# A change to a kernel

A Trainium2 kernel in raw Bass. Each change is traced through the code before it is run; then its result is given, and at the end why.

## The inputs

From the reference program:

~~~python
kernel_name = 'mk_gnn_resnorm_d4_gnn_r32_20a787'
~~~

The reference program's inputs, by name, type and shape:

~~~text
x: float32 [6250, 64]
src: int32 [100000]
dst: int32 [100000]
edge_attr_32: float32 [100000, 32]
edge_type_2: int32 [100000]
L0_gnn_relation_emb: float32 [2, 64]
L0_gnn_att_w: float32 [128, 1]
L0_gnn_att_b: float32 [1]
L0_gnn_W_w: float32 [64, 64]
L0_gnn_W_b: float32 [64]
L1_gnn_W_std: float32 [64, 64]
L1_gnn_a_src_std: float32 [64]
L1_gnn_a_dst_std: float32 [64]
L1_gnn_b_std: float32 [64]
L1_gnn_W_skip: float32 [128, 64]
L1_gnn_a_src_skip: float32 [64]
L1_gnn_a_dst_skip: float32 [64]
L1_gnn_b_skip: float32 [64]
L2_gnn_Wq: float32 [64, 64]
L2_gnn_bq: float32 [64]
L2_gnn_Wk: float32 [64, 64]
L2_gnn_bk: float32 [64]
L2_gnn_Wf: float32 [64, 64]
L2_gnn_bf: float32 [64]
L3_gnn_Wq: float32 [3, 64, 64]
L3_gnn_Wk: float32 [3, 64, 64]
L3_gnn_Wv: float32 [3, 64, 64]
L3_gnn_Wo: float32 [3, 64, 64]
L3_gnn_We: float32 [3, 32, 4]
L3_gnn_Wem: float32 [3, 160, 32]
L3_gnn_bem: float32 [3, 32]
L3_gnn_gn: float32 [3, 64]
L3_gnn_bn: float32 [3, 64]
L3_gnn_ge: float32 [3, 32]
L3_gnn_be: float32 [3, 32]
~~~

## The kernel

This version passes the check below. Parts that the changes do not touch are left out, as marked.

~~~python
from contextlib import ExitStack, contextmanager
import math
import numpy as np
import concourse.bass as bass
from concourse import mybir
F32 = mybir.dt.float32
I32 = mybir.dt.int32
BF16 = mybir.dt.bfloat16
ALU = mybir.AluOpType
ACT = mybir.ActivationFunctionType
AX = mybir.AxisListType
P = 128
N, E, D, DE, NH = 6250, 100000, 64, 32, 4
C = -(-N // P)
NP = P * C
K = 28
CHUNKS = 28
KT = K * CHUNKS
EP = P * KT
LOOPS = CHUNKS // 2
BIG = 1.0e30
REP = 4
# ... lines 23 to 70 left out
    def signals(self, names, pairs="", prefix=""):
# ... lines 72 to 74 left out
    def sbuf(self, name, shape, dtype=F32):
        return self.ctx.enter_context(scratch(self.nc, name, shape, dtype))
# ... lines 77 to 84 left out
def phase(nc):
    with ExitStack() as ctx:
# ... lines 87 to 89 left out
        with nc.Block(no_gpsimd_drain=True) as block:
            @block.gpsimd
            def _(gp):
                gp.dma_reset()
                for first, last in runs(h.num for h in s.sems):
                    gp.sem_clear(range(first, last + 1))
# ... lines 96 to 99 left out
def edge_rows(dram):
    return dram[0:EP, :].rearrange("(p k) w -> p k w", p=P)
def edge_rows_after(dram, n):
    return dram[n:EP + n, :].rearrange("(p k) w -> p k w", p=P)
def offset(ap):
    return bass.IndirectOffsetOnAxis(ap=ap, axis=0)
def bc(ap, n):
    return ap.unsqueeze(len(ap.shape)).to_broadcast([*ap.shape, n])
def mid(ap, n):
    return ap.unsqueeze(1).to_broadcast([ap.shape[0], n, ap.shape[1]])
def flat(ap):
    return ap.rearrange("p a b -> p (a b)")
# ... lines 112 to 118 left out
    return (work, later), (halves, dict(pairs=[P, 2, K, P]))
def start(nc, g, a):
    with phase(nc) as ph:
        tables, hots = start_tiles()
        work, later = ph.shared("work", *tables)
        halves, pairs = ph.shared("hots", *hots)
        later.update(pairs)
        later["b_rows"] = ph.sbuf("b_rows", [P, 2, K, D])[:]
        banks = ph.psum("banks", [P, 8, 512])[:]
        ph.now = ph.block(drained=False)
        ready = prepare(nc, g, a, ph, banks, work, halves, later["b_rows"])
# ... lines 130 to 136 stand in the diff
    lo_f, hi_f, work = (x[:, 0:KT] for x in (lo_f, hi_f, work))
    lo_hot, hi_hot, iota_w = (halves[n].bitcast(BF16) for n in "lo_hot hi_hot iota_w".split())
    iota_i = ph.sbuf("iota_i", [P, P], I32)
# ... lines 140 to 146 left out
    zeros = ph.sbuf("zeros", [P, 1568])
    empty = ph.sbuf("empty", [1, 72])
    count = ph.sbuf("count", [P, C])
    nonempty = ph.sbuf("nonempty", [P, C])
    sums = ph.sbuf("sums", [P, 4, C])
# ... lines 152 to 160 stand in the diff
    def _(sp):
        sp.dma_start(dst_i, a["dst_ext"]).then_inc(s["dst_loaded"], 16)
        sp.dma_start(src_i, a["src_pad"]).then_inc(s["loaded"], 16)
        sp.dma_start(typ_i, a["type_pad"]).then_inc(s["loaded"], 16)
        sp.dma_start(g.x[:], node_rows(a["x_pad"])).then_inc(s["loaded"], 16)
        sp.dma_start(gat_wT[:], a["gat_wT"]).then_inc(s["loaded"], 16)
        sp.dma_start(gat_a[:], a["gat_a"]).then_inc(s["loaded"], 16)
        sp.dma_start(g.gat_w[:, 0, 0:D], a["gat_w_skip"]).then_inc(s["loaded"], 16)
# ... lines 169 to 174 stand in the diff
        act.dma_start(g.d_b64[0:EP, :].rearrange("(p k) w -> p (k w)", p=P).rearrange("p (r x) -> p r x", x=1568),
                      mid(zeros[:], KT * D // 1568)).then_inc(s["b_zeroed"], 16)
        for r in range(REP):
            act.dma_start(g.d_acc[r][0:2 * NP, :].rearrange("(p k) w -> p (k w)", p=P)
                          .rearrange("p (r x) -> p r x", x=1568),
                          mid(zeros[:], 2 * C * D // 1568)).then_inc(s["acc_zeroed"], 16)
            act.dma_start(g.d_acc[r][2 * NP:, :], zeros[:, 0:D]).then_inc(s["acc_zeroed"], 16)
        act.dma_start(g.d_b1[0:EP, :].rearrange("(p k) w -> p (k w)", p=P), zeros[:, 0:KT]).then_inc(s["zeroed"], 16)
        n = 1
        for d in (g.d_b1, g.d_b64, g.d_b96):
            act.dma_start(d[EP:EP + 2 * K, :], zeros[0:2 * K, 0:d.shape[1]]).then_inc(s["zeroed"], 16)
            n += 1
        for d in (g.d_e66, g.d_e72):
            w = d.shape[1]
            act.dma_start(d[EP + 1:, :], zeros[:, 0:w]).then_inc(s["zeroed"], 16)
# ... lines 190 to 195 left out
    def _(gp):
# ... lines 197 to 202 left out
        for k in range(K):
            gp.indirect_dma_start(b_rows[:, 0, k, :], None, g.d_x[:, :],
                                  offset(dst_i[:, 1 + k:2 + k])).then_inc(s["first_rows"], 16)
        gp.wait_ge(s["first_rows"], 16 * K)
    @block.vector
    def _(v):
        link = Link(v, s["dve_link"])
# ... lines 210 to 212 left out
        nc.vector.memset(zeros[:], 0.0).then_inc(s["zeros_set"], 1)
# ... lines 214 to 224 left out
        with v.Fori(0, LOOPS) as t:
            for b in range(2):
                cols = bass.ds((2 * t + b) * K, K)
                v.wait_ge(s["onehot_used"][b], t + 1)
                nc.vector.tensor_tensor(lo_hot[:, b], iota_w[:], mid(lo_b[:, cols], P), ALU.is_equal)
                nc.vector.tensor_tensor(hi_hot[:, b], iota_w[:, 0:C, :], mid(hi_b[:, cols], C),
                                        ALU.is_equal).then_inc(s["onehot_ready"][b], 1)
# ... lines 232 to 242 left out
        nc.vector.tensor_copy(sums[:, 0], count[:]).then_inc(s["ready"], 1)
# ... lines 244 to 255 left out
        nc.vector.tensor_copy(g.idx_first[:], sums[:, 3]).then_inc(s["firsts_ready"], 1)
# ... lines 257 to 260 left out
        def table_row(out, ids, lo, lo_f, hi_f):
            link(nc.vector.tensor_scalar(lo, ids, P - 1, None, ALU.bitwise_and))
            link(nc.vector.tensor_tensor(hi_f, ids, lo, ALU.subtract))
            link(nc.vector.tensor_scalar(lo_f, lo, float(C), None, ALU.mult))
            link(nc.vector.scalar_tensor_tensor(out, hi_f, 1.0 / P, lo_f, ALU.mult, ALU.add))
        v.wait_ge(s["loaded"], 16 * LOADS)
# ... lines 267 to 281 stand in the diff
        link(nc.vector.tensor_scalar(g.cut[:], g.same[:, 0:KT], -1.0, BIG, ALU.add, ALU.mult))
        link(nc.vector.tensor_tensor(work[:], dst_f[:, 2:KT + 2], dst_f[:, 1:KT + 1], ALU.is_equal))
        link(nc.vector.scalar_tensor_tensor(work[:], work[:], 4.0 * EP, kpos[:], ALU.mult, ALU.add))
        link(nc.vector.tensor_reduce(bnd[:, 0:1], work[:], AX.X, ALU.min))
# ... lines 286 to 288 left out
        link(nc.vector.tensor_tensor(bnd[:, 3:4], bnd[:, 0:1], bnd[:, 2:3], ALU.subtract))
# ... lines 290 to 293 left out
        nc.vector.tensor_scalar(bnd[:, 5:6], bnd[:, 4:5], -1.0, BIG, ALU.add, ALU.mult).then_inc(s["ready"], 1)
# ... lines 295 to 299 left out
    def _(pe):
        for b in range(2):
            pe.sem_inc(s["onehot_used"][b], 1)
        pe.wait_ge(s["dve_link"], 1)
        nc.tensor.matmul(ps_hist[:, 0:C], zero_hot[:], zero_hot[:, 0:C], start=True, stop=False)
        with pe.Fori(0, LOOPS) as t:
            for b in range(2):
                pe.wait_ge(s["onehot_ready"][b], t + 1)
                for k in range(K):
                    mm = nc.tensor.matmul(ps_hist[:, 0:C], lo_hot[:, b, :, k], hi_hot[:, b, :, k],
                                          start=False, stop=False)
                mm.then_inc(s["onehot_used"][b], 1)
        nc.tensor.matmul(ps_hist[:, 0:C], zero_hot[:], zero_hot[:, 0:C],
                         start=False, stop=True).then_inc(s["hist_done"], 1)
# ... lines 314 to 319 stand in the diff
                         start=True, stop=True)
        nc.tensor.matmul(ps_w[:, 0:2], gat_wT[:, 0:2 * D], gat_a[:, 0:2], start=True, stop=True)
# ... lines 322 to 324 left out
def layer0_edges(nc, g, a, ph, banks, tiles, ready):
    BANK = 8
    SG = [(k, min(k + BANK, K)) for k in range(0, K, BANK)]
    KG = [(k, k + 4) for k in range(0, K, 4)]
    SG_BANKS = len(SG)
# ... lines 330 to 333 left out
    b_rows, pairs, earlier, sums = (tiles[n] for n in "b_rows pairs earlier sums".split())
    b_f = ph.sbuf("b_f", [P, 2, D, K])
    key_f = ph.sbuf("key_f", [P, 2, K])
# ... lines 337 to 345 left out
    dot = ph.sbuf("dot", [P, C])
    prime = ph.sbuf("prime", [1, 2 * REP])
    ps_key, ps_sum, ps_same = (banks[:, 0], banks[:, 1]), banks[:, 2:2 + SG_BANKS], (banks[:, 6], banks[:, 7])
# ... lines 349 to 353 left out
    def _(sp):
        sp.dma_start(relw[:], a["rel_rows"].partition_broadcast(P)).then_inc(s["loaded"], 16)
        sp.dma_start(att_b[:], a["att_b"].partition_broadcast(P)).then_inc(s["loaded"], 16)
        sp.wait_ge(s["x_spread"], 16 * C)
        with sp.Fori(0, LOOPS) as t:
            for b in range(2):
                cols = bass.ds((2 * t + b) * K, K)
# ... lines 361 to 363 left out
    def _(v):
# ... lines 365 to 382 left out
        with v.Fori(0, LOOPS) as t:
            for b in range(2):
                chunk = 2 * t + b
                link = Link(v, s["dve_link"], chunk * LINKS)
                cols = bass.ds(chunk * K, K)
# ... lines 388 to 397 left out
                first = b_f[:, b, :, 0]
                link(nc.vector.scalar_tensor_tensor(first, g.seed[:, 0:D], g.same[:, bass.ds(chunk * K, 1)], first,
                                                    ALU.mult, ALU.add))
                for f0, f1 in SPREAD:
                    part = flat(b_f[:, b, f0:f1, :])
# ... lines 403 to 419 left out
                nc.vector.tensor_copy(idx[:, b], idx_f[:]).then_inc(s["idx_ready"][b], 1)
                assert link.n == LINKS, link.n
    @block.tensor
    def _(pe):
        for b in range(2):
            pe.sem_inc(s["pairs_used"][b], 1)
        with pe.Fori(0, LOOPS) as t:
            for b in range(2):
                chunk = 2 * t + b
                pe.wait_ge(s["keys_f"], chunk + 1)
                for i, (k0, k1) in enumerate(KG):
                    if i >= 2:
                        pe.wait_ge(s["pairs_ready"], len(KG) * chunk + i - 1)
                    for k in range(k0, k1):
                        mm = nc.tensor.matmul(ps_key[i % 2][:, (k - k0) * P:(k - k0 + 1) * P],
# ... lines 435 to 440 left out
                for i, (k0, k1) in enumerate(SG):
                    for k in range(k0, k1):
                        mm = nc.tensor.matmul(ps_sum[:, i, (k - k0) * D:(k - k0 + 1) * D],
# ... lines 444 to 448 left out
        act.sem_inc(s["b_turned"], 1)
# ... lines 450 to 470 left out
    def _(gp):
# ... lines 472 to 475 left out
        gp.wait_ge(ready["firsts_ready"], 1)
        gp.wait_ge(ready["loaded"], 16 * 7)
# ... lines 478 to 480 left out
        gp.wait_ge(ready["acc_zeroed"], 16 * 2 * REP)
        with gp.Fori(0, LOOPS) as t:
            for b in range(2):
                chunk = 2 * t + b
                gp.wait_ge(s["idx_ready"][b], t + 1)
                gp.wait_ge(s["sums_copied"], chunk + 2)
                for k in range(K):
# ... lines 488 to 492 left out
                    gp.sem_inc(s["pool_steps"], 1)
                    gp.indirect_dma_start(g.d_acc[r][:, :], offset(idx[:, b, k:k + 1]), sums[:, b, k, :], None,
                                          compute_op=ALU.add).then_inc(added[b][r], 16)
        for r in range(REP):
            for b in range(2):
                gp.wait_ge(added[b][r], 16 * (PER * LOOPS + 1))
        gp.wait_ge(s["x_spread"], 16 * C)
NG = 7
GC = C // NG
GROUPS = [(j * GC, (j + 1) * GC) for j in range(NG)]
COLS = {"gat": 4}
PICKED = max(COLS.values())
SETS = 7
SET = C // SETS
assert SETS * SET == C
def edge_tiles(kind, update=False, clear=None, **_):
    X = COLS.get(kind, 0)
    H = NH if kind == "multi" else 1
    R = D + 2 * H
    TW = {"gat": D + 2, "dot": 2 * D, "multi": 2 * D + DE if update else 2 * D}[kind]
    BW = {"gat": 1, "dot": D, "multi": D + DE if update else D}[kind]
    EW = DE if kind == "multi" else 1
    tiles = dict(b_rows=[P, K, BW], b_f=[P, 2, BW, K], values=[P, 2, R, K], state=[P, 2, K, R],
                 prod=[P, K, D if kind != "gat" else 1], e_rows=[P, 2, K, EW],
# ... lines 517 to 523 stand in the diff
    FZ = D + H
    R = FZ + H
    table = {"gat": g.d_t66, "dot": g.d_t128, "multi": g.d_t160 if update else g.d_t128}[kind]
    TW = table.shape[1]
    v0 = TW - D if kind != "gat" else 0
    k0 = TW - 2 * D
    spread = {"gat": g.d_b1, "dot": g.d_b64, "multi": g.d_b96 if update else g.d_b64}[kind]
    BW = spread.shape[1]
    seed0 = D + 1 if kind == "gat" else 0
    states = g.d_e72 if kind == "multi" else g.d_e66
    multi = kind == "multi"
# ... lines 535 to 549 left out
    LINES = [(k, k + K // 4) for k in range(0, K, K // 4)]
    X = COLS.get(kind, 0)
    KG = K - X
# ... lines 553 to 559 stand in the diff
        tiles[n] for n in "b_rows b_f values state prod e_rows e_T pre sq zeros".split())
    idx = ph.sbuf("idx", [P, 2, K], I32)
    given = ph.sbuf("given", [P, FZ])
    maxima = ph.sbuf("maxima", [P, H, K + 1])
# ... lines 564 to 566 left out
    stat = ph.sbuf("stat", [P, 2, K])
    w_em = ph.sbuf("w_em", [P, P if update else 1])
    w_e = ph.sbuf("w_e", [P, 16])
# ... lines 570 to 582 stand in the diff
    weights = ps_w[:, 0:H * K].rearrange("p (h k) -> p h k", k=K)
    keep_z = ps_w[:, H * K:2 * H * K].rearrange("p (h k) -> p h k", k=K)
    keep = flat(ps_keep)[:, 0:(H * FR if multi else FR) * K].rearrange("p (f k) -> p f k", k=K)
    def e_columns(b, q):
        return e_rows[:, b, 4 * q:4 * q + 4, :].rearrange("p k f -> p (k f)")
    block = ph.now
    def pairs(eng, body):
        with eng.Fori(0, LOOPS - 1 if X else LOOPS) as t:
            for b in range(2):
                body(t, b, True)
# ... lines 593 to 598 stand in the diff
            sp.dma_start(w_e[:], a["w_e"]).then_inc(s["loaded"], 16)
# ... lines 600 to 605 stand in the diff
        for c in range(2):
# ... lines 607 to 628 stand in the diff
        if update:
            sp.wait_ge(s["e_stored"][0], 16 * (LOOPS + 1))
            sp.dma_start(e_rows[:, 0], edge_rows(g.d_edge)[:, 0:K, :]).then_inc(s["e_loaded"][0], 16)
    @block.gpsimd
    def _(gp):
        def gather(t, b, columns):
            gp.wait_ge(s["rows_used"][b], t + 1)
            gp.wait_ge(s["idx_ready"][b], t + 1)
            gp.sem_inc(s["pool_steps"], 1)
            for k in range(columns):
                gp.indirect_dma_start(rows[:, b, k, :], None, table[:, :],
                                      offset(idx[:, b, k:k + 1])).then_inc(s["gathered"][b], 16)
# ... lines 641 to 646 left out
        gp.wait_ge(ready["spread_done"], 16 * C)
        gp.wait_ge(ready["seeded"], 16)
        gp.wait_ge(s["gathered"][0], 16 * (KG * LOOPS + X))
        gp.wait_ge(s["gathered"][1], 16 * KG * LOOPS)
    @block.scalar
    def _(act):
        def turn_e(n):
            for half, (q0, q1) in enumerate(HALVES):
                act.wait_ge(s["e_turned"], 2 * n + half + 1)
                nc.scalar.copy(flat(e_T[:, q0:q1, :]), ps_eT[:, 0:(q1 - q0) * P]).then_inc(s["e_copied"], 1)
        def widen_mask(start):
            nc.scalar.copy(same_w[:, :, 1:], mid(g.same[:, bass.ds(start + 1, K - 1)], MR)).then_inc(s["mask_ready"], 1)
        def turn_b(chunk, b):
            act.wait_ge(s["b_loaded"], 16 * (chunk + 1))
            nc.scalar.copy(b_f[:, b], b_rows[:].rearrange("p k f -> p f k")).then_inc(s["b_turned"], 1)
        for b in range(2):
# ... lines 663 to 675 stand in the diff
            turn_b(b, b)
        if update:
            turn_e(0)
        def one(t, b, more):
            chunk = 2 * t + b
            cols = bass.ds(chunk * K, K)
            act.wait_ge(s["spread_done"], (PARTS + 1) * (chunk + 1))
            widen_mask((chunk + 1) * K)
            if multi and not update:
                turn_e(chunk)
            if update:
                act.wait_ge(s["pre_ready"], chunk + 1)
                nc.scalar.activation(flat(pre[:]), flat(pre[:]), ACT.Gelu_apprx_tanh).then_inc(s["gelu_done"], 1)
                act.wait_ge(s["centred"], chunk + 1)
                nc.scalar.activation(flat(sq[:]), flat(pre[:]), ACT.Square).then_inc(s["squared"], 1)
                act.wait_ge(s["var_ready"], chunk + 1)
                nc.scalar.activation(stat[:, 1], stat[:, 1], ACT.Sqrt).then_inc(s["rooted"], 1)
                turn_e(2 * chunk + 1)
                act.wait_ge(s["e_ready"][b], t + 1)
                act.dma_start(edge_rows(g.d_edge)[:, cols, :], e_rows[:, b]).then_inc(s["e_stored"][b], 16)
            act.wait_ge(s["logits_done"], chunk + 1)
            nc.scalar.activation(weights, factors[:, 1], ACT.Exp)
            if multi:
                nc.scalar.activation(keep_z[:, :, 1:], factors[:, 0, :, 1:], ACT.Exp)
            nc.scalar.activation(first_f[:], factors[:, 0, :, 0], ACT.Exp).then_inc(s["exps_done"], 1)
            for h in range(H):
                wide = nc.scalar.activation(keep[:, h * FR:(h + 1) * FR, 1:], mid(factors[:, 0, h, 1:], FR), ACT.Exp)
            wide.then_inc(s["factors_wide"], 1)
            if update:
                turn_e(2 * chunk + 2)
            act.wait_ge(s["spread_done"], (PARTS + 1) * (chunk + 1) + 1)
            turn_b(chunk + 2, b)
            act.wait_ge(s["stored"][b], 16 * (t + 1))
            act.wait_ge(s["states_done"], chunk + 1)
            nc.scalar.copy(state[:, b], values[:, b].rearrange("p f k -> p k f")).then_inc(s["states_turned"], 1)
            act.wait_ge(s["states_turned"], chunk + 3)
            act.dma_start(edge_rows(states)[:, cols, :], state[:, b]).then_inc(s["stored"][b], 16)
        pairs(act, one)
        for b in range(2):
            act.wait_ge(s["stored"][b], 16 * (LOOPS + 1))
            if update:
# ... lines 717 to 744 stand in the diff
        def turn(n, b):
            for half, (q0, q1) in enumerate(HALVES):
                if half:
                    pe.wait_ge(s["e_copied"], 2 * n + 1)
                for q in range(q0, q1):
                    mm = nc.tensor.transpose(ps_eT[:, (q - q0) * P:(q - q0 + 1) * P],
                                             e_columns(b, q), g.ident[:])
                mm.then_inc(s["e_turned"], 1)
        def old_product(chunk, b, round_, again=True):
            pe.wait_ge(s["e_loaded"][b], 16 * (round_ + 1))
# ... lines 755 to 757 left out
            for q in range(G4):
                if q % 4 == 0:
                    pe.wait_ge(s["e_copied"], 4 * chunk + q // 4 + 1)
                mm = nc.tensor.matmul(ps_em[:, q // 4, (q % 4) * P:(q % 4 + 1) * P], e_T[:, q, :],
                                      w_em[:], start=True, stop=True)
            mm.then_inc(s["e_product"], 1)
        if update:
            old_product(0, 0, 0, False)
        with pe.Fori(0, LOOPS) as t:
            for b in range(2):
                chunk = 2 * t + b
                if update:
                    pe.wait_ge(s["e_product"], chunk + 1)
                    pe.wait_ge(s["e_ready"][b], t + 1)
                    turn(2 * chunk + 1, b)
                else:
                    pe.wait_ge(s["e_loaded"][b], 16 * (t + 1))
                    turn(chunk, b)
                pe.wait_ge(s["we_read"], chunk + 1)
                for q in range(G4):
                    if q % 4 == 0:
                        pe.wait_ge(s["e_copied"], 2 * (turns * chunk + turns - 1) + q // 4 + 1)
                    mm = nc.tensor.matmul(ps_we[:, q * 16:(q + 1) * 16], e_T[:, q, :], w_e[:],
                                          start=True, stop=True)
                mm.then_inc(s["we_product"], 1)
                if update:
                    old_product(chunk + 1, 1 - b, t + b)
    LINKS = {"gat": 6, "dot": 7, "multi": 13 if update else 6}[kind] + (2 if X else 0)
    @block.vector
    def _(v):
        for b in range(2):
            nc.vector.tensor_copy(idx[:, b], g.src[:, b * K:b * K + K]).then_inc(s["idx_ready"][b], 1)
# ... lines 790 to 806 stand in the diff
            nc.vector.memset(zeros[:], 0.0).then_inc(s["zeros_set"], 1)
        nc.vector.memset(maxima[:], -BIG)
        nc.vector.memset(values[:, 1], 0.0)
        nc.vector.memset(keep[:, :, 0:1], 0.0)
        if multi:
            nc.vector.memset(keep_z[:, :, 0:1], 0.0)
        nc.vector.memset(same_w[:, :, 0:1], 0.0).then_inc(s["state_init"], 1)
        for b in range(2):
            v.sem_inc(s["states_turned"], 1)
        v.sem_inc(s["we_read"], 1)
# ... lines 817 to 819 left out
        def spread_part(chunk, b, start, i, before):
            if i == 0:
                v.wait_ge(s["b_turned"], chunk + 1)
                first = b_f[:, b, :, 0]
                nc.vector.scalar_tensor_tensor(first, before, g.same[:, bass.ds(start, 1)], first,
                                               ALU.mult, ALU.add).then_inc(s["spread_done"], 1)
                v.wait_ge(s["spread_done"], (PARTS + 1) * chunk + 1)
                v.wait_ge(s["mask_ready"], chunk + 1)
# ... lines 828 to 842 stand in the diff
            G, B, V = rows[:, b], b_f[:, b].rearrange("p f k -> p k f"), values[:, b]
            cut_c = g.cut[:, bass.ds(chunk * K, K)]
            def spread_next(i):
# ... lines 846 to 856 stand in the diff
                    last = nc.vector.tensor_tensor(pre[:, q0:q1], G[:, q0:q1, 0:DE], B[:, q0:q1, D:D + DE], ALU.add)
                    if i == 1:
# ... lines 859 to 861 left out
                nc.vector.tensor_tensor(flat(pre[:]), flat(pre[:]),
# ... lines 863 to 885 left out
                nc.vector.tensor_tensor(e[:, H2:], pre[:, H2:], mid(gs[:, 1], K - H2), ALU.add).then_inc(s["e_ready"][b], 1)
# ... lines 887 to 913 left out
            nc.vector.tensor_tensor(factors[:, 0], factors[:, 0], maxima[:, :, 1:], ALU.subtract).then_inc(s["logits_done"], 1)
# ... lines 915 to 923 left out
            nc.vector.tensor_tensor(V[:, 0:D, :].rearrange("p (h d) k -> p h d k", h=H),
                                    G[:, :, v0:v0 + D].rearrange("p k (h d) -> p h d k", h=H),
                                    weights.unsqueeze(2).to_broadcast([P, H, HF, K]),
                                    ALU.mult).then_inc(s["rows_used"][b], 1)
# ... lines 928 to 932 left out
            v.wait_ge(s["rows_used"][b], t + 2)
            link(nc.vector.tensor_tensor(V[:, 0:FZ, 0], V[:, 0:FZ, 0], given[:], ALU.add))
            v.wait_ge(s["factors_wide"], chunk + 1)
            if multi:
                nc.vector.tensor_tensor_scan(flat(V[:, D:FZ, :]), flat(keep_z), flat(V[:, D:FZ, :]), 0.0,
                                             ALU.mult, ALU.add)
            for f0, f1, m in SCANS:
                last = nc.vector.tensor_tensor_scan(flat(V[:, f0:f1, :]), flat(keep[:, m:m + f1 - f0, :]),
                                                    flat(V[:, f0:f1, :]), 0.0, ALU.mult, ALU.add)
            last.then_inc(s["states_done"], 1)
            v.wait_ge(s["states_done"], chunk + 1)
# ... lines 944 to 956 stand in the diff
        v.wait_ge(s["tail_saved"], 1)
PART_BUFS = 4
TURNS = ((0, 4), (4, GC))
assert C == NG * GC and GC <= 8
def node_tiles(kind, width=D, extra=False, w_o=None, out_w=0, out=None, **_):
    R = D + 2 * (NH if kind == "multi" else 1)
    summing = kind == "sum"
    tiles = dict(agg=[P, C, D], part=[P, PART_BUFS if summing else 1, 2, REP, GC * D if summing else 1],
# ... lines 965 to 970 left out
def nodes(nc, g, ph, banks, turned, tiles, kind, rows=None, bias=None, gelu=False, renew=False, w_o=None, h_norm=None, copy=None,
          store=None,
          width=D, weights=None, from_sbuf=False, extra=False, out_w=0, out=None, tables=(),
          spread=None, seed=None):
    H = NH if kind == "multi" else 1
    FZ = D + H
    R = FZ + H
    states = g.d_e72 if kind == "multi" else g.d_e66
    gat, multi, summing = kind == "gat", kind == "multi", kind == "sum"
# ... lines 980 to 992 left out
    place = {o: i for i, o in enumerate(order)}
    per = 512 // out_w if out_w else GC
    pieces = [(k, min(k + per, GC)) for k in range(0, GC, per)]
    NB = len(pieces)
    kin = width + (1 if extra else 0)
    groups = GROUPS
    loads = [x for x in (w_o, h_norm, bias, None if from_sbuf else weights) if x is not None]
# ... lines 1000 to 1004 left out
    agg, part, st, own, tmp = (tiles[n] for n in "agg part st own tmp".split())
# ... lines 1006 to 1024 left out
    ps_tails, ps_turn, ps_mix, ps_out = banks[:, 0], (banks[:, 1], banks[:, 2]), banks[:, 3], banks[:, 4:4 + NB]
# ... lines 1026 to 1048 left out
        for j, (c0, c1) in enumerate(groups if store is not None else ()):
# ... lines 1050 to 1053 left out
        for j, (c0, c1) in enumerate(groups if out_w else ()):
# ... lines 1055 to 1064 left out
    def _(v):
        link = Link(v, s["dve_link"])
# ... lines 1067 to 1099 left out
        def finish(j):
            cols = slice(*groups[j])
# ... lines 1102 to 1139 left out
        def normalise(j, n=0):
            cols = slice(*groups[j])
# ... lines 1142 to 1183 left out
    def _(act):
# ... lines 1185 to 1189 left out
        def functions(j):
            cols = slice(*groups[j])
# ... lines 1192 to 1226 left out
    def _(pe):
# ... lines 1228 to 1238 left out
        for p, (step, j) in enumerate(order):
            src, src_T, w = turned_rows(step, j)
            ready = "summed" if step == "mix" else "normed" if norm else "gelu_done"
            pe.wait_ge(s[ready], j + 1)
            for i, (k0, k1) in enumerate(TURNS):
                if p:
                    pe.wait_ge(s["turn_copied"], 2 * p - 1 + i)
                for k in range(k0, k1):
                    mm = nc.tensor.transpose(ps_turn[i][0:w, (k - k0) * P:(k - k0 + 1) * P],
# ... lines 1248 to 1250 left out
            if step == "mix":
# ... lines 1252 to 1255 left out
                for k in range(GC):
                    mm = nc.tensor.matmul(ps_mix[:, k * D:(k + 1) * D], agg_T[:, j % 2, k, :], w_o_sb[:],
                                          start=True, stop=True)
                mm.then_inc(s["mixed"], 1)
            else:
                for n, (k0, k1) in enumerate(pieces):
                    if j:
                        pe.wait_ge(s["result_copied"], NB * (j - 1) + n + 1)
                    for k in range(k0, k1):
                        mm = nc.tensor.matmul(ps_out[:, n, (k - k0) * out_w:(k - k0 + 1) * out_w],
# ... lines 1266 to 1269 left out
    def _(gp):
# ... lines 1271 to 1278 left out
        for j, (c0, c1) in enumerate(groups if not summing else ()):
# ... lines 1280 to 1282 left out
        if out_w:
            d, f0, f1 = spread
            for j, (c0, c1) in enumerate(groups):
                gp.wait_ge(s["result_copied"], NB * (j + 1))
# ... lines 1287 to 1292 left out
    return dict(s, copied=NB * NG)
def layer(nc, g, node, edge=None):
    with phase(nc) as ph:
        turned, rows = ph.shared("turned", *[f for f, _ in (node_tiles(**node), edge_tiles(**edge) if edge else ({}, {}))])
        wide, chunk = ph.shared("wide", *[f for _, f in (node_tiles(**node), edge_tiles(**edge) if edge else ({}, {}))])
        banks = ph.psum("banks", [P, 8, 512])[:]
        ph.now = ph.block()
        ready = nodes(nc, g, ph, banks, turned, wide, **node)
# ... lines 1301 to 1304 left out
def build(nc, a, out):
    g = Graph()
    with ExitStack() as ctx:
        def sb(name, shape, dt=F32):
            return ctx.enter_context(nc.sbuf_tensor(name, shape, dt))
        def dram(name, shape, dt=F32):
            return nc.dram_tensor(name, shape, dt, kind="Internal").ap()
        g.x, g.h = sb("x", [P, C, D]), sb("h", [P, C, D])
        g.ident, g.ones, g.iota = sb("ident", [P, P]), sb("ones", [P, P]), sb("iota", [P, P])
        g.before, g.after = sb("before", [P, P]), sb("after", [P, P])
        g.pcol = sb("pcol", [P, 1])
        g.row = sb("row", [P, C])
# ... lines 1317 to 1323 stand in the diff
        g.idx_first, g.idx_last = sb("idx_first", [P, C], I32), sb("idx_last", [P, C], I32)
        g.seed, g.tail = sb("seed", [P, 96]), sb("tail", [P, 72])
        g.gat_w = sb("gat_w", [P, 2, D + 2])
        g.d_x = a["x_pad"]
        g.d_acc = [dram(f"d_acc{r}", [ACC_ROWS, D]) for r in range(REP)]
        g.d_b1, g.d_b64, g.d_b96 = (dram(f"d_b{w}", [B_ROWS, w]) for w in (1, 64, 96))
        g.d_e66, g.d_e72 = (dram(f"d_e{w}", [E_ROWS, w]) for w in (66, 72))
# ... lines 1331 to 1336 stand in the diff
        with scratch(nc, "proj", [P, C, D + 2]) as proj:
            g.proj = proj
            gat = dict(out=proj, out_w=D + 2, from_sbuf=True, tables=[(g.d_t66, 0, D + 2)],
                       spread=(g.d_b1, D + 1, D + 2), seed=(g.d_t66, D + 2))
            std = dict(gat, weights=g.gat_w[0:D, 1, :])
            layer(nc, g, dict(kind="sum", rows=g.x, w_o=a["l0_w"], **std), dict(kind="gat"))
            with nc.Fori(0, 3):
                layer(nc, g, dict(kind="gat", rows=g.h, bias=a["b_std"], gelu=True, **std), dict(kind="gat"))
# ... lines 1345 to 1347 left out
            layer(nc, g, dict(kind="gat", rows=g.x, bias=a["b_skip"], renew=True, weights=a["l2_w"], extra=True,
                              out_w=3 * D, tables=[(g.d_t128, 0, 2 * D), (g.d_q64, 2 * D, 3 * D)],
                              spread=(g.d_b64, 2 * D, 3 * D), seed=(g.d_q64, D)), dict(kind="dot", a=a))
        layer(nc, g, dict(kind="dot", rows=g.x, copy=g.h, weights=a["l3_w0"], extra=True, out_w=192,
                          tables=[(g.d_t128, 0, 128), (g.d_q64, 128, 192)], spread=(g.d_b64, 128, 192),
                          seed=(g.d_q64, D)), dict(kind="multi", a=w_edges(0)))
        with nc.Fori(0, 2) as i:
            layer(nc, g, dict(kind="multi", rows=g.h, w_o=a["w_o"][i], h_norm=a["h_norm"][i], weights=a["l3_w"][i + 1],
                              extra=True, out_w=256, tables=[(g.d_t160, 0, 160), (g.d_q96, 160, 256)],
                              spread=(g.d_b96, 160, 256), seed=(g.d_q96, 96)),
                  dict(kind="multi", a=w_edges(i + 1), update=True))
        layer(nc, g, dict(kind="multi", w_o=a["w_o"][2], h_norm=a["h_norm"][2], store=out))
# ... lines 1360 to 1421 left out
~~~

## The check

Each version is built for the chip and then run in the instruction-level simulator with its race detector on. The run must end, and the outputs must be finite and agree with the reference within bounds. A version can fail by a data race, a semaphore race, a deadlock, NaN or inf, wrong values, a read of memory that it has not written, or a refusal by the build. The simulator fills memory that was never written with NaN and refuses most reads of bytes that still belong to an earlier tile. The race detector takes semaphore waits and drains, with what follows from them, as order. Queue order serves between TensorE's matmuls and transposes, except in the row-tile case below; on another engine it does not order a compute instruction's write after an earlier compute instruction's read, whatever the distance. It also counts as data races, when nothing orders them, two engines on one PSUM bank and 32-partition quadrant, reads included; two matmuls from different row tiles of one tiling mode into one bank and quadrant; and two Pool instructions in which different Q7 cores both read or both write the same 16 partitions, the cores being counted from each operand's start partition. A wait on an engine's compute instruction covers its earlier compute instructions. Most reads of SBUF or PSUM bytes last written under another tensor's name are refused, padding included.

## Change 1, to the kernel above

~~~diff
--- before.py
+++ after.py
@@ -130,7 +130,7 @@
         layer0_edges(nc, g, a, ph, banks, later, ready)
 def prepare(nc, g, a, ph, banks, tiles, halves, b_rows):
     s = ph.signals("dst_loaded loaded hist_done dve_link pool_link pe_done zeros_set zeroed b_zeroed acc_zeroed ready "
-                   "first_rows firsts_ready", "onehot_ready onehot_used", prefix="start_")
+                   "first_rows firsts_ready keys_set keys_turned keys_stored", "onehot_ready onehot_used", prefix="start_")
     dst_i, lo_i, src_i, typ_i, kpos = (tiles[n].bitcast(I32) for n in "dst_i lo_i src_i typ_i kpos".split())
     dst_f, lo_f, hi_f, work = (tiles[n] for n in "dst_f lo_f hi_f work".split())
     lo_i, src_i, typ_i, kpos = (x[:, 0:KT] for x in (lo_i, src_i, typ_i, kpos))
@@ -152,9 +152,12 @@
     bnd = ph.sbuf("bnd", [P, 8])
     set_i = ph.sbuf("set_i", [P, CHUNKS, PICKED], I32)
     set_f = ph.sbuf("set_f", [P, CHUNKS, PICKED])
+    set_row = ph.sbuf("set_row", [P, CHUNKS + 1, PICKED])
+    turned_keys = ph.sbuf("turned_keys", [(CHUNKS + 1) * PICKED, P])
     gat_wT = ph.sbuf("gat_wT", [D, D + 2 * D])
     gat_a = ph.sbuf("gat_a", [D, 4])
     ps_hist, ps_cum, ps_tot, ps_w = (banks[:, i] for i in range(2, 6))
+    ps_turn = ps_cum[0:(CHUNKS + 1) * PICKED, 128:256]
     block = ph.now
     LOADS = 7
     @block.sync
@@ -169,6 +172,9 @@
         sp.dma_start(g.gat_w[0:D, 1, 0:D], a["gat_w_std"]).then_inc(s["loaded"], 16)
         sp.wait_ge(s["dst_loaded"], 16)
         sp.wait_ge(s["loaded"], 16 * LOADS)
+        sp.wait_ge(s["keys_set"], 2)
+        sp.dma_start(g.d_key.rearrange("(r p) -> r p", p=P), turned_keys[:]).then_inc(s["keys_stored"], 16)
+        sp.wait_ge(s["keys_stored"], 16)
     @block.scalar
     def _(act):
         act.wait_ge(s["zeros_set"], 1)
@@ -267,15 +273,19 @@
         table_row(g.src[:, 0:KT], src_i[:], lo_i[:], lo_f[:], hi_f[:])
         link(nc.vector.memset(g.src[:, KT:], 0))
         link(nc.vector.memset(g.in_set[:], 0.0))
-        link(nc.vector.memset(g.set_row[:], 0.0))
+        link(nc.vector.memset(set_row[:, CHUNKS:, :], 0.0))
         columns = hi_f.rearrange("p (c k) -> p c k", k=K)[:, :, K - PICKED:]
         link(nc.vector.tensor_scalar(set_i[:], columns, 37.0 / P, None, ALU.mult))
         link(nc.vector.tensor_scalar(set_i[:], set_i[:], 8, None, ALU.logical_shift_right))
         link(nc.vector.tensor_scalar(set_f[:], set_i[:], float(SET), None, ALU.mult))
         link(nc.vector.scalar_tensor_tensor(g.in_set[:, 0:CHUNKS, :], columns, 1.0 / P, set_f[:],
                                             ALU.mult, ALU.subtract))
-        link(nc.vector.tensor_tensor(g.set_row[:, 0:CHUNKS, :], set_f[:],
-                                     lo_f.rearrange("p (c k) -> p c k", k=K)[:, :, K - PICKED:], ALU.add))
+        nc.vector.tensor_tensor(set_row[:, 0:CHUNKS, :], set_f[:],
+                                lo_f.rearrange("p (c k) -> p c k", k=K)[:, :, K - PICKED:],
+                                ALU.add).then_inc(s["keys_set"], 1)
+        v.wait_ge(s["keys_set"], 1)
+        v.wait_ge(s["keys_turned"], 1)
+        nc.vector.tensor_copy(turned_keys[:], ps_turn).then_inc(s["keys_set"], 1)
         table_row(g.dst0[:], dst_i[:, 1:2], lo_i[:, 0:1], lo_f[:, 0:1], hi_f[:, 0:1])
         link(nc.vector.scalar_tensor_tensor(g.key[:], typ_i[:], float(NP), g.src[:, 0:KT], ALU.mult, ALU.add))
         link(nc.vector.tensor_copy(g.row[:], row_i[:]))
@@ -314,6 +324,8 @@
         pe.wait_ge(s["ready"], 1)
         nc.tensor.matmul(ps_cum[:, 0:C], g.before[:], sums[:, 0], start=True, stop=True)
         nc.tensor.matmul(ps_tot[:, 0:C], g.ones[:], sums[:, 0], start=True, stop=True).then_inc(s["pe_done"], 1)
+        pe.wait_ge(s["keys_set"], 1)
+        nc.tensor.transpose(ps_turn, flat(set_row[:]), g.ident[:]).then_inc(s["keys_turned"], 1)
         pe.wait_ge(s["loaded"], 16 * LOADS)
         pe.wait_ge(s["ready"], 2)
         nc.tensor.matmul(ps_tot[0:68, 128:256], bnd[:, 5:6].to_broadcast([P, 68]), g.ident[:],
@@ -517,7 +529,7 @@
                  e_T=[P, K // 4 if kind == "multi" else 1, P], pre=[P, K, EW], sq=[P, K, EW],
                  zeros=[P, K if clear is not None else 1, 96])
     if X:
-        tiles.update(hot=[P, X, SETS, P // 2], split=[P, 3, C, TW // 2], found=[P, X, SET, TW])
+        tiles.update(hot=[P, 2, X, SETS, P], keys=[P, 2, X, P], found=[P, X, SET, TW])
     return dict(rows=[P, 2, K, TW]), tiles
 def edges(nc, g, ph, banks, rows, tiles, ready, kind, a=None, update=False, clear=None):
     H = NH if kind == "multi" else 1
@@ -553,7 +565,7 @@
     s = ph.signals("pool_steps sp_steps we_read state_init dve_link logits_done exps_done loaded e_turned e_copied "
                    "e_product we_product pre_ready gelu_done centred squared var_ready rooted tail_saved "
                    "b_loaded b_turned spread_done mask_ready factors_wide states_done states_turned zeros_set "
-                   "split_hi split_rest split_mid split_done keys keys_turned hot_made cols_done cols_taken",
+                   "keys_loaded hot_made cols_done cols_taken first_copied",
                    "idx_ready e_loaded gathered rows_used stored e_ready e_stored", "edge_")
     rows = rows["rows"]
     b_rows, b_f, values, state, prod, e_rows, e_T, pre, sq, zeros = (
@@ -570,13 +582,11 @@
     gs = ph.sbuf("gs", [P, 2, DE])
     prime = ph.sbuf("prime", [1, 4])
     if X:
-        key_f = ph.sbuf("key_f", [P, X])
         member = ph.sbuf("member", [P, X, SET])
-        hot, split, found = tiles["hot"].bitcast(BF16), tiles["split"].bitcast(BF16), tiles["found"]
+        hot, keys, found = tiles["hot"], tiles["keys"], tiles["found"]
         first_rows = g.row.rearrange("p (s c) -> p s c", c=SET)[:, :, 0]
-        rest = flat(tiles["state"].rearrange("p b k r -> p (b k) r"))[:, 0:C * TW].rearrange("p (c w) -> p c w", w=TW)
-        ps_key = banks[:, 0, 0:X * P].rearrange("p (x e) -> p x e", e=P)
-        ps_col = banks[:, 1:1 + X, 0:SET * TW]
+        ps_first = banks[:, 0, 0:SETS]
+        ps_cols = [banks[:, 1 + i, 0:SET * TW] for i in range(X)]
     ps_eT, ps_em, ps_we, ps_same, ps_w, ps_keep = (
         banks[:, 0], banks[:, 1:3], banks[:, 3], banks[:, 5, 256:] if X else banks[:, 4], banks[:, 5], banks[:, 6:8])
     same_w = ps_same[:, 0:MR * K].rearrange("p (f k) -> p f k", k=K)
@@ -593,6 +603,8 @@
         if X:
             for b in range(2):
                 body(LOOPS - 1, b, False)
+    def chunk_keys(n):
+        return g.d_key[bass.ds(n * X * P, X * P)].partition_broadcast(P)
     @block.sync
     def _(sp):
         if multi:
@@ -600,6 +612,8 @@
             if update:
                 sp.dma_start(w_em[:], a["w_em"]).then_inc(s["loaded"], 16)
                 sp.dma_start(gs[:], a["e_norm"].partition_broadcast(P)).then_inc(s["loaded"], 16)
+        for n in range(1, 3 if X else 1):
+            sp.dma_start(keys[:, n % 2], chunk_keys(n)).then_inc(s["keys_loaded"], 16)
         if clear is not None:
             sp.wait_ge(s["zeros_set"], 1)
         sp.wait_ge(ready["spread_done"], 16 * C)
@@ -607,22 +621,26 @@
             if c:
                 sp.wait_ge(s["b_turned"], c)
             sp.dma_start(b_rows[:], edge_rows(spread)[:, c * K:c * K + K, :]).then_inc(s["b_loaded"], 16)
-        with sp.Fori(0, LOOPS) as t:
-            for b in range(2):
-                chunk = 2 * t + b
-                cols = bass.ds(chunk * K, K)
-                if multi:
-                    if update:
-                        sp.wait_ge(s["e_stored"][b], 16 * (t + 1))
-                    sp.sem_inc(s["sp_steps"], 1)
-                    sp.dma_start(e_rows[:, b], edge_rows(g.d_edge)[:, cols, :]).then_inc(s["e_loaded"][b], 16)
-                sp.wait_ge(s["b_turned"], chunk + 2)
-                sp.dma_start(b_rows[:], edge_rows_after(spread, 2 * K)[:, cols, :]).then_inc(s["b_loaded"], 16)
-                if clear is not None:
-                    sp.dma_start(edge_rows(clear)[:, cols, :], zeros[:]).then_inc(s["e_stored"][b], 16)
-                if kind == "dot":
-                    sp.dma_start(edge_rows(g.d_edge)[:, cols, :],
-                                 edge_rows(a["edge_pad"])[:, cols, :]).then_inc(s["e_stored"][b], 16)
+        def one(t, b, more):
+            chunk = 2 * t + b
+            cols = bass.ds(chunk * K, K)
+            if multi:
+                if update:
+                    sp.wait_ge(s["e_stored"][b], 16 * (t + 1))
+                sp.sem_inc(s["sp_steps"], 1)
+                sp.dma_start(e_rows[:, b], edge_rows(g.d_edge)[:, cols, :]).then_inc(s["e_loaded"][b], 16)
+            sp.wait_ge(s["b_turned"], chunk + 2)
+            sp.dma_start(b_rows[:], edge_rows_after(spread, 2 * K)[:, cols, :]).then_inc(s["b_loaded"], 16)
+            if X and more:
+                sp.sem_inc(s["sp_steps"], 1)
+                sp.wait_ge(s["hot_made"], X * (chunk + 1))
+                sp.dma_start(keys[:, 1 - b], chunk_keys(chunk + 3)).then_inc(s["keys_loaded"], 16)
+            if clear is not None:
+                sp.dma_start(edge_rows(clear)[:, cols, :], zeros[:]).then_inc(s["e_stored"][b], 16)
+            if kind == "dot":
+                sp.dma_start(edge_rows(g.d_edge)[:, cols, :],
+                             edge_rows(a["edge_pad"])[:, cols, :]).then_inc(s["e_stored"][b], 16)
+        pairs(sp, one)
         if kind == "dot" or clear is not None:
             for b in range(2):
                 sp.wait_ge(s["e_stored"][b], 16 * LOOPS)
@@ -663,13 +681,6 @@
             act.dma_start(prime[0:1, b:b + 1], g.d_x[0:1, 0:1]).then_inc(s["stored"][b], 16)
             if update:
                 act.dma_start(prime[0:1, 2 + b:3 + b], g.d_x[0:1, 0:1]).then_inc(s["e_stored"][b], 16)
-        if X:
-            act.wait_ge(ready["result_copied"], ready["copied"])
-            for c0, c1 in GROUPS:
-                nc.scalar.copy(split[:, 0, c0:c1, :], g.proj[:, c0:c1, 0:TW]).then_inc(s["split_hi"], 1)
-            for j, (c0, c1) in enumerate(GROUPS):
-                act.wait_ge(s["split_rest"], j + 1)
-                nc.scalar.copy(split[:, 1, c0:c1, :], rest[:, c0:c1, :]).then_inc(s["split_mid"], 1)
         act.wait_ge(s["state_init"], 1)
         widen_mask(0)
         for b in range(2):
@@ -717,28 +728,22 @@
                 act.wait_ge(s["e_stored"][b], 16 * (LOOPS + 1))
     @block.tensor
     def _(pe):
-        def columns(n):
-            pe.wait_ge(s["keys"], n)
-            pe.wait_ge(s["hot_made"], X * (n - 1) + 1)
+        def columns(n, place, first=False):
             for i in range(X):
-                mm = nc.tensor.matmul(ps_key[:, i, :], key_f[:, i:i + 1].to_broadcast([P, P]), g.ident[:],
-                                      start=True, stop=True)
-            mm.then_inc(s["keys_turned"], 1)
-            pe.wait_ge(s["cols_taken"], n)
-            for i in range(X):
-                pe.wait_ge(s["hot_made"], X * (n - 1) + i + 2)
+                if not first:
+                    pe.wait_ge(s["cols_taken"], X * (n - 2) + i + 1)
+                pe.wait_ge(s["hot_made"], X * (n - 1) + i + 1)
                 for j in range(SETS):
-                    for part in range(3):
-                        mm = nc.tensor.matmul(ps_col[:, i, :], hot[:, i, j, :],
-                                              flat(split[:, part, j * SET:(j + 1) * SET, :]),
-                                              start=j == 0 and part == 0, stop=j == SETS - 1 and part == 2)
+                    mm = nc.tensor.matmul(ps_cols[i], hot[:, place, i, j, :],
+                                          flat(g.proj[:, j * SET:(j + 1) * SET, :]),
+                                          start=j == 0, stop=j == SETS - 1)
                 mm.then_inc(s["cols_done"], 1)
         if X:
-            pe.wait_ge(s["split_done"], len(GROUPS))
-            columns(1)
+            pe.wait_ge(ready["result_copied"], ready["copied"])
+            columns(1, 1, True)
             with pe.Fori(0, LOOPS - 1) as t:
                 for b in range(2):
-                    columns(2 * t + b + 2)
+                    columns(2 * t + b + 2, b)
         if not multi:
             return
         pe.wait_ge(s["loaded"], 16 * (3 if update else 1))
@@ -790,17 +795,8 @@
         for b in range(2):
             v.sem_inc(s["rows_used"][b], 1)
         if X:
-            v.sem_inc(s["cols_taken"], 1)
-            v.sem_inc(s["hot_made"], 1)
-            nc.vector.tensor_copy(key_f[:], g.set_row[:, 1, :]).then_inc(s["keys"], 1)
-            for j, (c0, c1) in enumerate(GROUPS):
-                v.wait_ge(s["split_hi"], j + 1)
-                nc.vector.tensor_tensor(rest[:, c0:c1, :], g.proj[:, c0:c1, 0:TW], split[:, 0, c0:c1, :],
-                                        ALU.subtract).then_inc(s["split_rest"], 1)
-            for j, (c0, c1) in enumerate(GROUPS):
-                v.wait_ge(s["split_mid"], j + 1)
-                nc.vector.tensor_tensor(split[:, 2, c0:c1, :], rest[:, c0:c1, :], split[:, 1, c0:c1, :],
-                                        ALU.subtract).then_inc(s["split_done"], 1)
+            nc.vector.tensor_copy(ps_first, first_rows).then_inc(s["first_copied"], 1)
+            v.wait_ge(s["first_copied"], 1)
         v.wait_ge(ready["spread_done"], 16 * C)
         v.wait_ge(ready["seeded"], 16)
         if clear is not None:
@@ -828,15 +824,16 @@
             part = flat(b_f[:, b, i * PW:(i + 1) * PW, :])
             mask = ps_same[:, 0:PW * K]
             nc.vector.tensor_tensor_scan(part, mask, part, 0.0, ALU.mult, ALU.add).then_inc(s["spread_done"], 1)
-        def one_hots(n):
-            v.wait_ge(s["keys_turned"], n)
+        def one_hots(n, place):
+            v.wait_ge(s["keys_loaded"], 16 * n)
             for i in range(X):
-                nc.vector.tensor_tensor(hot[:, i], mid(ps_key[:, i, :], SETS), bc(first_rows, P),
+                nc.vector.tensor_tensor(hot[:, place, i], mid(keys[:, place, i, :], SETS), bc(ps_first, P),
                                         ALU.is_equal).then_inc(s["hot_made"], 1)
         for i in range(PARTS):
             spread_part(0, 0, 0, i, g.seed[:, seed0:seed0 + BW])
         if X:
-            one_hots(1)
+            one_hots(1, 1)
+            one_hots(2, 0)
         def one(t, b, more):
             chunk = 2 * t + b
             link = Link(v, s["dve_link"], chunk * LINKS)
@@ -846,11 +843,7 @@
                 spread_part(chunk + 1, 1 - b, (chunk + 1) * K, i, b_f[:, b, :, K - 1])
             v.wait_ge(s["spread_done"], (PARTS + 1) * (chunk + 1))
             v.wait_ge(s["gathered"][b], 16 * (KG * (t + 1) + (X if b == 0 else 0)))
-            if X:
-                v.wait_ge(s["cols_taken"], chunk + 1)
             nc.vector.tensor_copy(idx[:, b], g.src[:, bass.ds((chunk + 2) * K, K)]).then_inc(s["idx_ready"][b], 1)
-            if X and more:
-                nc.vector.tensor_copy(key_f[:], g.set_row[:, chunk + 2, :]).then_inc(s["keys"], 1)
             if update:
                 e = e_rows[:, b]
                 for i, (q0, q1) in enumerate(LINES):
@@ -944,13 +937,15 @@
             if X and (more or b == 0):
                 link(nc.vector.tensor_tensor(member[:], mid(g.iota[:, 0:SET], X), bc(g.in_set[:, chunk + 1, :], SET),
                                              ALU.is_equal))
-                v.wait_ge(s["cols_done"], X * (chunk + 1))
-                link(nc.vector.tensor_tensor(found[:], ps_col.rearrange("p x (c w) -> p x c w", w=TW), bc(member[:], TW),
-                                             ALU.mult))
-                nc.vector.tensor_reduce(rows[:, 1 - b, KG:K, :], found.rearrange("p x c w -> p x w c"), AX.X,
-                                        ALU.add).then_inc(s["cols_taken"], 1)
+                for i in range(X):
+                    v.wait_ge(s["cols_done"], X * chunk + i + 1)
+                    nc.vector.tensor_tensor(found[:, i], ps_cols[i].rearrange("p (c w) -> p c w", w=TW),
+                                            bc(member[:, i], TW), ALU.mult).then_inc(s["cols_taken"], 1)
+                v.wait_ge(s["cols_taken"], X * (chunk + 1))
+                link(nc.vector.tensor_reduce(rows[:, 1 - b, KG:K, :], found.rearrange("p x c w -> p x w c"), AX.X,
+                                             ALU.add))
             if X and more:
-                one_hots(chunk + 2)
+                one_hots(chunk + 3, 1 - b)
             assert link.n == LINKS or not more, (kind, update, link.n)
         pairs(v, one)
         nc.vector.tensor_copy(g.tail[:, 0:R], values[:, 1, :, K - 1]).then_inc(s["tail_saved"], 1)
@@ -1317,7 +1312,7 @@
         g.same, g.cut = sb("same", [P, KT + 2 * K]), sb("cut", [P, KT])
         g.src = sb("src", [P, KT + 2 * K], I32)
         g.key = sb("key", [P, KT])
-        g.in_set, g.set_row = sb("in_set", [P, CHUNKS + 2, PICKED]), sb("set_row", [P, CHUNKS + 2, PICKED])
+        g.in_set = sb("in_set", [P, CHUNKS + 2, PICKED])
         g.attention = sb("attention", [P, 2, C])
         g.pass_cut = sb("pass_cut", [68, P])
         g.dst0, g.idx_join = sb("dst0", [P, 1], I32), sb("idx_join", [P, 1], I32)
@@ -1331,6 +1326,7 @@
         g.d_t66, g.d_t128, g.d_t160 = (dram(f"d_t{w}", [NP, w]) for w in (66, 128, 160))
         g.d_q64, g.d_q96 = dram("d_q64", [NP, 64]), dram("d_q96", [NP, 96])
         g.d_edge = dram("d_edge", [EP, DE])
+        g.d_key = dram("d_key", [(CHUNKS + 1) * PICKED * P])
         start(nc, g, a)
         def w_edges(i):
             return {k: a[k][i] for k in ("w_e", "w_em", "e_norm")}
~~~

### Trace

1. The diff, hunk by hunk.
 - `prepare`: adds `keys_set`, `keys_turned`, `keys_stored`; new SBUF `set_row` [128,29,4] and `turned_keys` [116,128]; `ps_turn` is bank 3, partitions 0:116, columns 128:256.
 - SP (`prepare`): stores `turned_keys` to DRAM `g.d_key`.
 - Vector (`prepare`): fills `set_row`, then copies `ps_turn` out.
 - PE (`prepare`): one transpose.
 - `edge_tiles`: `hot` [128,2,4,7,128] and `keys` [128,2,4,128], both fp32; `split` goes.
 - `edges`: signals `keys_loaded`, `first_copied`; `ps_first` in bank 0, `ps_cols` in banks 1 to 4.
 - SP: two key loads up front, then one per chunk in `one`.
 - Scalar: split copies removed. PE: `columns` now multiplies by fp32 `g.proj`.
 - Vector: `one_hots(n, place)` reads `keys`; `found` is formed per column.
 - `build`: `g.set_row` dropped, `g.d_key` of 29*4*128 = 14848 words added.

2. Is the start transpose ordered? Vector memsets row 28 of `set_row` under a link, writes rows 0 to 27 and raises `keys_set` to 1. PE waits for 1, writes `ps_turn` and raises `keys_turned`. Vector waits for that, copies, and raises `keys_set` to 2. SP waits for 2, stores, and waits for `keys_stored` 16. The transpose input is [128,116] and its output [116,128], fp32 on both sides. Bank 3 was written by the `ps_cum` matmul; Vector's earlier accesses precede `keys_set` 1 and are covered by that wait. PE's next matmuls use banks 4 and 5. PE needs `keys_set` 1 before Vector's `ready` 2, and Vector comes to them in that order. No cycle shows.

3. Are the key indices right? `d_key` row r = 4*chunk + x holds 128 keys, so `chunk_keys(n)` starts at 512n and takes 512. Start: n=1 goes to place 1, n=2 to place 0. In `one`, chunk 0 loads n=3 into place 1; chunk 13 (b=1) loads n=16 into place 0; the last with `more`, chunk 25, loads n=28 into place 0, words 14336 to 14847. That is exactly in bounds, and row 28 was memset. The DMA pairs a [128,512] source with a [128,4,128] destination, equal in count; whether the builder wants equal shapes is not shown.

4. PE columns. `columns(1, 1, True)` waits `hot_made` 1 to 4 and uses place 1. At t=0, b=0, `columns(2, 0)` waits `cols_taken` 1 to 4 and `hot_made` 5 to 8. The last is `columns(27, 1)`. Vector's last use, chunk 26, waits `cols_done` 105 to 108, and 27*4 = 108. Each bank gets 7 matmuls, first `start`, last `stop`, 7*66 = 462 fp32 columns, under 512. Banks 1 to 4 are separate from the mask half of bank 5. The counts close.

5. Reuse of `hot`. Chunk 0 calls `one_hots(3, 1)` into place 1, last read by `columns(1)`; Vector has just waited `cols_done` 4. For chunk 13, `one_hots(16, 0)` follows `cols_done` 56, the end of `columns(14)`, which used place 0. Closed. `found` is rewritten only after the linked reduce of the previous chunk. Links in this part: `member` and the reduce, two, as `LINKS` adds for X.

6. Reuse of `keys`. SP at chunk 0 waits `hot_made` 4, which means `one_hots(1)` has finished reading place 1, before overwriting it with n=3. At chunk 25 it waits 104, the end of `one_hots(26)`, place 0. The write after read is ordered.

7. Read after write of `keys` is the other direction. SP issues
 `for n in range(1, 3 if X else 1): sp.dma_start(keys[:, n % 2], chunk_keys(n)).then_inc(s["keys_loaded"], 16)`
 so n=1 and n=2 leave back to back with nothing between them, on one semaphore. Vector's `one_hots(1, 1)` does `v.wait_ge(s["keys_loaded"], 16 * n)`, a wait for 16. Can this be met by the wrong increments? "DMA: Bandwidth & Descriptors" in the Trainium skill says that a DMA raises its count as its engines finish independently, that completion is not FIFO per issuing engine, and that two DMAs in flight sharing one semaphore can satisfy a partial wait before the first has landed. With 8 increments from n=1 and 8 from n=2 the value is 16 while half of the first load is missing. Does something else hold n=2 back? SP has no wait between the two iterations. Does something hold Vector until 32? Its preceding waits are `spread_done`, `seeded`, `state_init`, `b_turned`, `mask_ready` and `first_copied`; none names `keys_loaded`. The suspicion stands.

8. Does the loop repeat it? At chunk 0, SP needs `hot_made` 4, which shows that the wait for 16 passed. At chunk 13 SP waits for 56, and `one_hots(15)` can be waiting for 240 while n=16 is issued. The two-place buffer has one shared semaphore, unlike `gathered`, `stored` and `e_loaded`, which are split by b. `b_loaded` is single, but each of its loads follows `b_turned` of the previous one.

9. Remaining places. `ps_first` is written by Vector in bank 0 and read only by Vector after `first_copied`; GAT has no e-transposes in bank 0. PE waits `result_copied` before reading `g.proj`. `keys` lies in memory shared with node tiles, and SP's node waits are left out, so that handover is undecided. `hot` plus `keys` is 32768 bytes against 26572 for the old `hot` and `split`; the total cannot be formed. `d_key` is stored and awaited in the start phase, before any layer reads it.

10. Weighing. Indices, banks, places and the write-after-read side all close. The shared `keys_loaded` count does not: the wait for 240 can be met by increments of two unordered DMAs in the first GAT layer. This structure exists on every schedule, although stale data occurs only on some. The detector would be expected to report it as a semaphore race, with a data race on `keys` as the nearby alternative. Build doubts (space, DMA shapes) are weaker.

Verdict before the run: it fails with a semaphore race (chance of passing: 22 in 100).

### Result

The version failed with a semaphore race.

~~~text
SemaphoreRace: DVE (I-3209) waits for semaphore $210 edge_keys_loaded >= 48, which can be met by SP (I-2414) (incremented it to 48) and also by SP (I-2435) (incremented it to 64): on hardware the wait may pass after either.
~~~

## Trying a fix

Step 8 found this fault: one `keys_loaded` serves two places. Here `one_hots(3, 1)` waits for 48; SP's n=3 load raises the count to 48, while n=4, issued after `hot_made` 8, raises it to 64 without being ordered behind that wait or that load. Each place needs its own count.

~~~diff
--- before.py
+++ after.py
@@ -566,6 +566,6 @@
                    "e_product we_product pre_ready gelu_done centred squared var_ready rooted tail_saved "
                    "b_loaded b_turned spread_done mask_ready factors_wide states_done states_turned zeros_set "
-                   "keys_loaded hot_made cols_done cols_taken first_copied",
-                   "idx_ready e_loaded gathered rows_used stored e_ready e_stored", "edge_")
+                   "hot_made cols_done cols_taken first_copied",
+                   "idx_ready e_loaded gathered rows_used stored e_ready e_stored keys_loaded", "edge_")
     rows = rows["rows"]
     b_rows, b_f, values, state, prod, e_rows, e_T, pre, sq, zeros = (
@@ -614,5 +614,5 @@
                 sp.dma_start(gs[:], a["e_norm"].partition_broadcast(P)).then_inc(s["loaded"], 16)
         for n in range(1, 3 if X else 1):
-            sp.dma_start(keys[:, n % 2], chunk_keys(n)).then_inc(s["keys_loaded"], 16)
+            sp.dma_start(keys[:, n % 2], chunk_keys(n)).then_inc(s["keys_loaded"][n % 2], 16)
         if clear is not None:
             sp.wait_ge(s["zeros_set"], 1)
@@ -635,5 +635,5 @@
                 sp.sem_inc(s["sp_steps"], 1)
                 sp.wait_ge(s["hot_made"], X * (chunk + 1))
-                sp.dma_start(keys[:, 1 - b], chunk_keys(chunk + 3)).then_inc(s["keys_loaded"], 16)
+                sp.dma_start(keys[:, 1 - b], chunk_keys(chunk + 3)).then_inc(s["keys_loaded"][1 - b], 16)
             if clear is not None:
                 sp.dma_start(edge_rows(clear)[:, cols, :], zeros[:]).then_inc(s["e_stored"][b], 16)
@@ -825,6 +825,6 @@
             mask = ps_same[:, 0:PW * K]
             nc.vector.tensor_tensor_scan(part, mask, part, 0.0, ALU.mult, ALU.add).then_inc(s["spread_done"], 1)
-        def one_hots(n, place):
-            v.wait_ge(s["keys_loaded"], 16 * n)
+        def one_hots(loads, place):
+            v.wait_ge(s["keys_loaded"][place], 16 * loads)
             for i in range(X):
                 nc.vector.tensor_tensor(hot[:, place, i], mid(keys[:, place, i, :], SETS), bc(ps_first, P),
@@ -834,5 +834,5 @@
         if X:
             one_hots(1, 1)
-            one_hots(2, 0)
+            one_hots(1, 0)
         def one(t, b, more):
             chunk = 2 * t + b
@@ -946,5 +946,5 @@
                                              ALU.add))
             if X and more:
-                one_hots(chunk + 3, 1 - b)
+                one_hots(t + 2, 1 - b)
             assert link.n == LINKS or not more, (kind, update, link.n)
         pairs(v, one)
~~~

Each place starts with one load and gains one per turn, so the waits are 16, then 16 * (t + 2), ending at 224 after 14 loads. The next load into a place follows `hot_made` of its previous reader, hence that reader's wait. One more semaphore is needed, still fewer edge signals than before change 1. What remains is a hidden fault: the handover of `keys` from node memory rests on left-out waits, and later chunks are not yet shown clean. Chance of passing: 83 in 100.

The patched version passed the check.

The pass confirms that one `keys_loaded` count per place removes the reported race and that no fault of shapes, space or the handover of `keys` shows in the check; the patched version was not run on a chip. The patch cures the fault: both places, the loads ahead of the loop and `chunk_keys` stay as the change made them. It adds no wait and gives up no overlap; its price is one semaphore.

## Why change 1 failed

A wait for at least a count shows that a given load has landed only if the increments it does not count are ordered after the wait, or after the increments it counts. `hot_made` frees the place of two loads back, so it says nothing of the load in between. Before the change the keys came from `g.set_row` in SBUF, through Vector's `key_f` copy, with no DMA to count.

A chip could be harmed too: "DMA: Bandwidth & Descriptors" in the Trainium skill says a shared count can be filled by the later DMA's early engines, leaving stale bytes. Here these would be place 1's old keys, giving wrong one-hots (not run).

The trace in hindsight. The forecast was right, and step 8 decided it. Step 7 suspects the wait for 16, while the message names a wait inside the loop. Step 8's pattern at chunk 13 (`hot_made` 56, wait 240, load n=16) is the same as the reported one at chunk 1. The result does not say why the wait for 16 was not the one named. The patched version keeps the DMA shapes of step 3, the sizes of step 9 and the handover of the shared memory, left open there, so its pass settles these for the check.

To carry over. When a change double-buffers DMA loads on one counting semaphore, check for each load that the consumer has passed the previous load's wait before the next is issued, or that the previous load is known to have landed; a wait that only frees the buffer place two loads back shows neither.
